# A change to a kernel

A Trainium2 kernel in raw Bass. Each change is traced through the code before it is run; then its result is given, and at the end why.

## The inputs

From the reference program:

~~~python
kernel_name = 'mk_gnn_resnorm_d4_gnn_r8_b9cd20'
~~~

The reference program's inputs, by name, type and shape:

~~~text
x: float32 [6250, 96]
src: int32 [106250]
dst: int32 [106250]
edge_attr_4: float32 [106250, 4]
edge_weight: float32 [106250]
L0_gnn_W1: float32 [96, 96]
L0_gnn_b1: float32 [96]
L0_gnn_W2: float32 [96, 96]
L0_gnn_b2: float32 [96]
L1_gnn_Wl1: float32 [96, 96]
L1_gnn_bl1: float32 [96]
L1_gnn_Wr1: float32 [96, 96]
L1_gnn_Wl2: float32 [96, 96]
L1_gnn_bl2: float32 [96]
L1_gnn_Wr2: float32 [96, 96]
L2_gnn_mlp_w: float32 [96, 192]
L2_gnn_mlp_b: float32 [96]
L3_gnn_W_node: float32 [96, 96]
L3_gnn_b_node: float32 [96]
L3_gnn_g_node: float32 [96]
L3_gnn_beta_node: float32 [96]
L3_gnn_W_edge: float32 [4, 96]
L3_gnn_b_edge: float32 [96]
L3_gnn_g_edge: float32 [96]
L3_gnn_beta_edge: float32 [96]
L3_gnn_W_msg: float32 [288, 96]
L3_gnn_b_msg: float32 [96]
L3_gnn_g_msg: float32 [96]
L3_gnn_beta_msg: float32 [96]
~~~

## The kernel

This version passes the check below. Parts that the changes do not touch are left out, as marked.

~~~python
import concourse.bass as bass
from concourse import mybir
from contextlib import ExitStack
def build(nc, x, pairs, weight_rows, edges, tails, mats_dram, rows_dram, bias_rows, cols, w_edge, out, N, E, F, FE):
    mats = list(mats_dram)
    fp32, bf16, fp16, i32 = mybir.dt.float32, mybir.dt.bfloat16, mybir.dt.float16, mybir.dt.int32
    ALU, ACT, AX = mybir.AluOpType, mybir.ActivationFunctionType, mybir.AxisListType
    P, U = 128, 8
    GE = P * U
    NG = -(-E // GE)
    NG += -NG % 4
    NT = NG * U
# ... lines 13 to 17 left out
    NCH = NB // CB
# ... lines 19 to 39 left out
    GT = GFIRST * U
# ... lines 41 to 47 left out
    with ctx:
# ... lines 49 to 125 left out
        arena = sb("arena", [P, ARENA])
# ... lines 127 to 191 left out
        ea_ring = [in_tab(n * P).bitcast(bf16)[0:KE, :].rearrange("p (g h e) -> p g h e", h=2, e=P) for _, n in EPIECE]
# ... lines 193 to 282 left out
        with nc.Block() as block:
            @block.vector
            def _(eng):
# ... lines 286 to 336 left out
                f_out = f_far[:, 0:NT - GT]
                link(nc.vector.tensor_scalar(gathB, grpB[:, GFIRST:NG], float(NODE0 - P), None, ALU.max))
                link(nc.vector.tensor_scalar(f_out, dstf[:, GT:NT], float(NODE0), 2.0 * MISS, ALU.is_lt, ALU.mult))
                link(nc.vector.tensor_tensor(f_out, f_out, dstf[:, GT:NT], ALU.add))
                by_group = f_out.rearrange("p (g u) -> p g u", u=U)
                link(nc.vector.tensor_tensor(by_group, by_group, gathB.unsqueeze(2).to_broadcast([P, NGATH, U]), ALU.subtract))
                link(nc.vector.tensor_scalar(f_out, f_out, MISS, None, ALU.min))
                link(nc.vector.tensor_copy(flat(grel), f_out))
# ... lines 345 to 413 left out
            @block.gpsimd
            def _(eng):
# ... lines 416 to 454 left out
            @block.sync
            def _(eng):
                eng.dma_start(first_i, edges["dst"][0:1, :].to_broadcast([P, FT])).then_inc(s_first, 16)
                eng.dma_start(dst_i[:, 0:FT], edges["dst"]).then_inc(s_dst, 16)
                eng.wait_ge(s_pad, 7)
                eng.dma_start(dst_i[0:RT, FT:FT + 1], tails["dst"].rearrange("(p u) -> p u", u=1)).then_inc(s_dst, 16)
                for c in range(ECH):
                    at, wide = c * ECOLS, min(ECOLS, FULL_H * P - c * ECOLS)
                    eng.dma_start(spare[c * UF4:(c + 1) * UF4, 0:wide], edges["ea"][:, at:at + wide]).then_inc(s_ea, 16)
                eng.dma_start(spare[P - UF4:P - UF4 + LAST_T * FE, ECOLS - P:ECOLS], edges["ea_last"]).then_inc(s_ea, 16)
                eng.dma_start(spare[P - UF4 + LAST_T * FE:P - UF4 + (LAST_T + 1) * FE, ECOLS - P:ECOLS - P + RT], tails["ea"]).then_inc(s_ea, 16)
                eng.dma_start(flat(idx_all[:, :, :])[:, 0:FT], edges["src"]).then_inc(s_src, 16)
                eng.dma_start(flat(idx_all[:, :, :])[0:RT, FT:FT + 1], tails["src"].rearrange("(p u) -> p u", u=1)).then_inc(s_src, 16)
                for i, name in enumerate(bias_rows):
                    eng.dma_start(brow[0:1, i, :], rows_dram[name].rearrange("(a f) -> a f", a=1)).then_inc(s_bias, 16)
                eng.dma_start(X[:, 0:NB - 1, :], x[0:(NB - 1) * P, :].rearrange("(b p) f -> p b f", p=P)).then_inc(s_w, 16)
                eng.dma_start(X[0:N - (NB - 1) * P, NB - 1, :], x[(NB - 1) * P:N, :]).then_inc(s_w, 16)
                for i, name in enumerate(mats):
                    eng.dma_start(M[0:F, i, :], mats_dram[name]).then_inc(s_w, 16)
                for name, b in BIAS_ROW.items():
                    eng.dma_start(M[F:F + 1, mats.index(name), :], rows_dram[b].rearrange("(a f) -> a f", a=1)).then_inc(s_w, 16)
                for i, name in enumerate(cols):
                    eng.dma_start(col[:, i:i + 1], rows_dram[name].rearrange("(f a) -> f a", a=1)).then_inc(s_w, 16)
                for c in range(PARTS):
                    for u in range(UH):
                        o = (c * UH + u) * FE
                        eng.dma_start(wf[o:o + FE, u, :], w_edge).then_inc(s_w, 16)
                eng.wait_ge(s_w, 16 * (2 + len(mats) + len(BIAS_ROW) + len(cols) + PARTS * UH))
                eng.wait_ge(s_src, 32)
                for part in range(3):
                    eng.wait_ge(s_act, part + 1)
                    for row in range(PARTS):
                        if E_PARTS[row] == part:
                            for c in range(ECH):
                                eng.dma_start(eaT_dram[c, row * UF4:(row + 1) * UF4, :], ea_part[part][c * UF4:(c + 1) * UF4, :]).then_inc(s_ea6, 16)
            @block.tensor
            def _(eng):
                eng.wait_ge(s_const, 7)
                eng.wait_ge(s_dve, step["groups"])
                nc.tensor.transpose(ps01[0:NG, 0, :], gmin, ident[:, :])
                nc.tensor.transpose(ps01[0:NG, 4, :], gmax, ident[:, :]).then_inc(s_pe, 1)
                eng.wait_ge(s_dve, step["spread"])
                nc.tensor.matmul(ps23[:, 0, 0:NG], spread_in[0:NG, 0, :], ident[0:NG, 0:NG], start=True, stop=True)
                nc.tensor.matmul(ps23[:, 4, 0:NG], spread_in[0:NG, 1, :], ident[0:NG, 0:NG], start=True, stop=True).then_inc(s_pe, 1)
                eng.wait_ge(s_bias, 16 * len(bias_rows))
                eng.wait_ge(s_mask, 4)
                nc.tensor.matmul(flat(ps45[:, 0:4, :])[:, 0:5 * F], ones_row[0:1, :], brow[0:1, 0:5, :].rearrange("a b f -> a (b f)"),
                                 start=True, stop=True).then_inc(s_pe, 1)
                for h in range(2):
                    for i, (name, source) in enumerate((("rel", run_c), ("src", run_d))):
                        eng.wait_ge(s_dve, step[name, h])
                        if i:
                            eng.wait_ge(s_bias, 16 * len(bias_rows) + 1)
                        for v in range(h * HV, (h + 1) * HV):
                            last = nc.tensor.transpose(bank_of(windows_ps[i], v), source[0:NVT, v * P:(v + 1) * P], ident[0:NVT, 0:NVT])
                        if h:
                            last.then_inc(s_pe, 1)
                eng.wait_ge(s_dve, step["cover"])
                for h in range(2):
                    last = nc.tensor.matmul(cover_ps, cover[0:NVT, h:h + 1], one_col[0:NVT, :], start=h == 0, stop=h == 1)
                last.then_inc(s_pe, 1)
                eng.wait_ge(s_dve, step["ok"])
                nc.tensor.matmul(ok_ps, ones_row[0:1, :], ok, start=True, stop=True).then_inc(s_pe, 1)
            @block.scalar
            def _(eng):
                eng.wait_ge(s_dve, step["first"])
                for v in range(NV):
                    if v:
                        eng.wait_ge(s_sign, v)
                    nc.scalar.activation(first_lt, first_f, ACT.Sign, bias=bound_lo[:, v:v + 1], scale=-1.0,
                                         accum_out=within[:, v:v + 1]).then_inc(s_sign, 1)
                eng.wait_ge(s_pad, 7)
                eng.wait_ge(s_ea, 16 * EA_LOADS)
                for part, source, after in ((0, ea_all, 0), (1, ea_rest, 1), (2, ea_rest, 2)):
                    if after:
                        eng.wait_ge(s_less, after)
                    nc.scalar.activation(ea_part[part], source, ACT.Copy).then_inc(s_act, 1)
                eng.wait_ge(s_pe, 3)
                nc.scalar.activation(flat(bias_all[:, :, :]), flat(ps45[:, 0:4, :])[:, 0:5 * F], ACT.Copy).then_inc(s_bias, 1)
                eng.wait_ge(s_bias, 16 * len(bias_rows) + 1)
# ... lines 535 to 565 left out
        keys_out, w_runs, ea_in = sem("keys_out"), sem("w_runs"), [sem(f"ea_in{i}") for i in range(2)]
# ... lines 567 to 578 left out
        UNITS = [(kind == 0, i) for _, kind, i in order]
# ... lines 580 to 616 left out
        def bc(ap):
            return ap.unsqueeze(2).to_broadcast([P, CB, F])
# ... lines 619 to 628 left out
        with nc.Block() as block:
            @block.sync
            def _(eng):
# ... lines 632 to 682 left out
            @block.gpsimd
            def _(eng):
# ... lines 685 to 745 left out
            @block.scalar
            def _(eng):
# ... lines 748 to 859 left out
            @block.vector
            def _(eng):
# ... lines 862 to 941 left out
                for c in range(NCH):
                    b = slice(c * CB, (c + 1) * CB)
                    nc.vector.tensor_tensor(TAB[:, b, :], X[:, b, :], bc(dinv[:, b]), ALU.mult).then_inc(rows_up, 1)
# ... lines 945 to 950 left out
                def first(r, c):
# ... lines 952 to 959 left out
                    if r == 1:
                        nc.vector.scalar_tensor_tensor(out=TAB[:, b, :], in0=got_ps, scalar=0.0, in1=bc(dinv2[:, b]),
# ... lines 962 to 964 left out
                    elif r == 2:
                        nc.vector.scalar_tensor_tensor(out=t, in0=got_ps, scalar=0.0, in1=bc(dinv[:, b]), op0=ALU.max, op1=ALU.mult).then_inc(prod_read, 1)
                        eng.wait_ge(prod_read, k + 1)
                        link(nc.vector.tensor_tensor(t, t, X[:, b, :], ALU.add))
                    else:
                        nc.vector.tensor_tensor(t, got_ps, bc(rdeg[:, b]), ALU.mult).then_inc(prod_read, 1)
# ... lines 971 to 981 left out
                def second_half(r, c):
# ... lines 983 to 987 left out
                    link(nc.vector.tensor_tensor(tt3[c % 2], tt3[c % 2], bc(s1[c % 2]), ALU.add))
                    nc.vector.tensor_tensor(X[:, b, :], tt3[c % 2], bc(v1[c % 2]), ALU.mult).then_inc(rows_up, 1)
# ... lines 990 to 1096 left out
            @block.tensor
            def _(eng):
# ... lines 1099 to 1323 left out
        v1r = [small[:, 16:16 + CB], small[:, 24:24 + CB]]
# ... lines 1325 to 1336 left out
        STEPS = []
# ... lines 1338 to 1347 left out
        assert sum(is_build for is_build, _, _ in STEPS) == NTW and TOTAL == NTW + WBLK * NB
        CLOCK = [0]
        for is_build, _, _ in STEPS:
# ... lines 1351 to 1354 left out
        BUILD_AT = {t: s for s, (is_build, t, _) in enumerate(STEPS) if is_build}
# ... lines 1356 to 1382 left out
        with nc.Block() as block:
            @block.gpsimd
            def _(eng):
                S = strays(eng)
                eng.wait_ge(stored, 16 * NCH)
                with eng.Fori(0, S) as i:
                    n = i + S * (ROUNDS - 1)
                    eng.wait_ge(l_sum, n + S)
                    nc.gpsimd.tensor_copy(l_idx_sb[:, :], flat(idx_all[:, :, :])[:, bass.ds(i % NT, 1)]).then_inc(l_idx, 1)
                    eng.wait_ge(l_idx, n + 1)
                    eng.sem_inc(loop_gate, 1)
                    eng.indirect_dma_start(
                        out=stray_row, out_offset=None, in_=table[:, :],
                        in_offset=bass.IndirectOffsetOnAxis(ap=l_idx_sb[:, 0:1], axis=0)).then_inc(ws_rows, 16)
                for k in range(NWG):
                    if k >= NROW:
                        eng.wait_ge(summed, k - NROW + 1)
                    elif k == NROW - 1:
                        eng.wait_ge(nd_bias, 1)
                    eng.sem_inc(loop_gate, 1)
                    for u in range(U):
                        eng.indirect_dma_start(
                            out=wrows[k % NROW][:, u, :], out_offset=None, in_=table[:, :],
                            in_offset=bass.IndirectOffsetOnAxis(ap=idx_all[:, WFIRST + k, u:u + 1], axis=0)).then_inc(gathered[k % NROW], 16)
            @block.sync
            def _(eng):
                for c in range(1, ECH):
                    for i, (g, n) in enumerate(EPIECE):
                        eng.wait_ge(er_ps, (c - 1) * EGC + g + n)
                        eng.dma_start(ea_ring[i].rearrange("p g h e -> p (g h e)"), eaT_dram[c, :, g * 2 * P:(g + n) * 2 * P]).then_inc(ea_in[i], 16)
                eng.wait_ge(wapplied, WBLK)
                for c in range(2):
                    eng.dma_start(ea_chunk[c][0:KE, :, :, :].rearrange("p g h e -> p (g h e)"), eaT_dram[c, :, :]).then_inc(m_ea[c], 16)
                for c in range(NCH):
                    eng.wait_ge(p_p, c + 1)
                    eng.dma_start(table[c * CW:(c + 1) * CW, :].rearrange("(b p) f -> p b f", p=P), TAB[:, c * CB:(c + 1) * CB, :]).then_inc(p_tab, 16)
            @block.scalar
            def _(eng):
# ... lines 1421 to 1464 left out
                for c in range(-1, NCH + 2):
                    if c + 1 < NCH:
                        squares(eng, ttr[(c + 1) % 3], sqr[(c + 1) % 2], c + 1)
                    if 0 <= c < NCH:
                        stddev(eng, v1r[c % 2], c)
# ... lines 1470 to 1473 left out
            @block.vector
            def _(eng):
# ... lines 1476 to 1549 left out
                for s in range(TOTAL):
                    is_build, t, _ = STEPS[s]
# ... lines 1552 to 1578 left out
                def second(c):
                    inverse(eng, Chain(eng, nd_link, c, 1), v1r[c % 2], c)
                    nc.vector.tensor_tensor(X[:, c * CB:(c + 1) * CB, :], ttr[c % 3], bc(v1r[c % 2]), ALU.mult).then_inc(nd_out, 1)
                first(0)
                for c in range(NCH):
# ... lines 1584 to 1587 left out
                    sum_squares(eng, sqr[c % 2], v1r[c % 2], c)
# ... lines 1589 to 1593 left out
            @block.tensor
            def _(eng):
# ... lines 1596 to 1796 left out
        with nc.Block() as block:
            @block.gpsimd
            def _(eng):
                K = passes(eng)
                eng.wait_ge(p_tab, 16 * NCH)
                with eng.Fori(0, K) as k:
                    for g in range(NG):
                        eng.wait_ge(q["hs"], k * NG + max(g - NROW + 3, 2))
                        if g == NROW - 1:
                            eng.wait_ge(q_pass, k + 1)
                        eng.sem_inc(loop_gate, 1)
                        for u in range(U):
                            eng.indirect_dma_start(
                                out=rows[g % NROW][:, u, :], out_offset=None, in_=table[:, :],
                                in_offset=bass.IndirectOffsetOnAxis(ap=idx_all[:, g, u:u + 1], axis=0)).then_inc(gathered[g % NROW] if g < NG - 1 else last_in[u // 2], 16)
            @block.sync
            def _(eng):
                K = passes(eng)
                eng.wait_ge(p_split, 1)
                for r in range(2):
                    eng.dma_start(qtable[NP + r * (P // 2):NP + (r + 1) * (P // 2), :], qpad[r * (P // 2):(r + 1) * (P // 2), :]).then_inc(m_q[r], 16)
                for c in range(NCH):
                    eng.wait_ge(p_split, c + 2)
                    eng.dma_start(qtable[c * CW:(c + 1) * CW, :].rearrange("(b p) f -> p b f", p=P), qst3[c % 2]).then_inc(m_q[c % 2], 16)
                for r in range(2):
                    eng.wait_ge(m_q[r], Q_STORED[r])
                eng.dma_start(aggX[F:F + 1, 0:NP], degrow.rearrange("(a b) p -> a (b p)", a=1)).then_inc(f_deg, 16)
                eng.wait_ge(f_deg, 16)
                eng.wait_ge(rows_zero, 7)
                for r in range(2):
                    eng.dma_start(qwin[r][OUT:OUT + 1, :], negative).then_inc(neg_in, 16)
                eng.wait_ge(neg_in, 32)
                with eng.Fori(0, K) as k:
                    eng.wait_ge(q_pass, k + 1)
                    eng.sem_inc(loop_gate, 1)
                    for g in range(NG):
                        at = eng.value_load(basek_i[0:1, g:g + 1], min_val=0, max_val=NP)
                        eng.wait_ge(q["pre"], k * NG + g + 1)
                        eng.dma_start(qwin[g % 2][0:WIN, :], qtable[bass.ds(at, WIN), :]).then_inc(q_win[g % 2], 16)
                        if g % EGC == EGC - 1:
                            c = g // EGC
                            eng.wait_ge(q["er"], k * NG + g + 3)
                            eng.dma_start(ea_chunk[c % 2][0:KE, :, :, :].rearrange("p g h e -> p (g h e)"), eaT_dram[(c + 2) % ECH, :, :]).then_inc(m_ea[c % 2], 16)
                    for i in range(2):
                        eng.wait_ge(m_ea[i], k * (ECH // 2 * 16) + (ECH // 2 + 1) * 16)
                        eng.sem_inc(loop_gate, 1)
            @block.scalar
            def _(eng):
# ... lines 1845 to 1919 left out
            @block.vector
            def _(eng):
# ... lines 1922 to 2060 left out
            @block.tensor
            def _(eng):
# ... lines 2063 to 2109 left out
                    def preact(g, r, half):
                        wait("ers", g)
                        wait("ohTs", g)
                        wait("hs", g - 1)
                        eng.wait_ge(q_win[r], (k * (NG // 2) + half) * 16 + 16)
                        for u in range(U):
                            nc.tensor.matmul(ps23[:, u, 0:F], big[:, u * P:(u + 1) * P], M[:, mats.index("Wfeat"), :], start=True, stop=False)
                            for part in range(3):
                                last = nc.tensor.matmul(ps23[:, u, 0:F], ohT_sb[:, u, :], qwin[r][:, part * F:(part + 1) * F],
                                                        start=False, stop=part == 2)
                        last.then_inc(q["pre"], 1)
                    def node_result(i):
                        if i == 0:
                            eng.wait_ge(nb_link, k * NB_LINKS + NB_LINKS)
                        for j, b in enumerate(range(i * NODE_TILES, min(NB, (i + 1) * NODE_TILES))):
                            last = nc.tensor.matmul(node_ps[(NODE_MM + 2 * i) % 2][:, j, :], spare[0:F + 1, b * P:(b + 1) * P], nodes_scale, start=True, stop=True)
                        return last
                    def sums(g, s):
                        r = s % 2
                        if g < NG - 1:
                            wait("relu", g)
                        if g - 2 in NODE_AT:
                            eng.wait_ge(nf_add, k * NADD + NODE_AT[g - 2] + 1)
                        wait("msq", g - 2)
                        eng.wait_ge(acc_done, k * NG + MSG0 + g + 1)
                        ps = (ps6, ps7)[r]
                        for u in range(U):
                            if g == NG - 1 and u % 2 == 0:
                                eng.wait_ge(last_relu, k * (U // 2) + (LAST_RELU0 + u // 2 + 1))
                            last = nc.tensor.matmul(ps[0:F, 0:TOT], h32[s][:, u, :], operand[s][:, u, :], start=(u == 0), stop=(u == U - 1))
                        if g == NODE_BN + 1:
                            eng.wait_ge(nb_link, k * NB_LINKS + NB_LINKS - 1)
                            last = nc.tensor.matmul(node_ps[r][0:F + 1, 0, :], node_cols, centring, start=True, stop=True)
                        if g in NODE_AT:
                            last = node_result(NODE_AT[g])
                        last.then_inc(summed, 1)
                    def step(g):
                        if g + 1 < NG:
                            preact(g + 1, (g + 1) % 2, (g + 1) // 2)
                        if g + 2 < NG:
                            operands(g + 2, (g + 2) % 4)
                        sums(g, g % 4)
                    operands(0, 0)
                    preact(0, 0, 0)
                    operands(1, 1)
                    for g in range(NG):
                        step(g)
        f_link, f_T, f_out, f_d = sem("f_link"), sem("f_T"), sem("f_out"), sem("f_d")
        f_dma, F_DMA0 = [keys_out, s_back, stored], [32, 96, 16 * NCH]
        f_read = sem("f_read")
        root0 = roots[0]
        FINAL_LINKS = BN_LINKS + 3
        ot = [big[:, 0:CB * F].rearrange("p (b f) -> p b f", f=F), big2[:, 0:CB * F].rearrange("p (b f) -> p b f", f=F), rows[2][:, 0:CB, :]]
        ttf = [work[1][:, 0:CB * F].rearrange("p (b f) -> p b f", f=F), work[2][:, 0:CB * F].rearrange("p (b f) -> p b f", f=F), rows[0][:, 0:CB, :]]
        sqf = [big3[:, 0:CB * F].rearrange("p (b f) -> p b f", f=F), rows[1][:, 0:CB, :]]
        sums_scale, scale_cols = work[3][0:F + 1, 0:F], work[3][0:F, 2 * F:3 * F + 1]
        with nc.Block() as block:
            @block.scalar
            def _(eng):
                batch_stddev(eng, 0, bn_var, bn_sd, 1)
                for c in range(-1, NCH):
                    if c + 1 < NCH:
                        squares(eng, ttf[(c + 1) % 3], sqf[(c + 1) % 2], c + 1 + root0)
                    if c >= 0:
                        stddev(eng, v1r[c % 2], c + root0)
            @block.vector
            def _(eng):
                link = Chain(eng, bn_link, EDGE_LINKS, FINAL_LINKS)
                batchnorm(eng, link, h_total, msq[:, :], E, "g_msg", "beta_msg", 0, bn_var, bn_sd, 1)
                link(nc.vector.tensor_scalar(scale_cols[:, 0:F], ident[0:F, 0:F], bcol(0), None, ALU.mult))
                link(nc.vector.tensor_copy(scale_cols[:, F:F + 1], bcol(1)))
                eng.sem_inc(f_d, 1)
                eng.wait_ge(bn_pe, 3)
                link(nc.vector.tensor_copy(sums_scale, ps6[0:F + 1, 0:F]))
                link.done()
                eng.sem_inc(f_d, 1)
                def first(c):
                    eng.wait_ge(f_T, c + 1)
                    nc.vector.tensor_tensor(ttf[c % 3], psA[c % 2][:, 0:CB, 0:F], X[:, c * CB:(c + 1) * CB, :], ALU.add).then_inc(nd_var, 1)
                    eng.wait_ge(nd_var, c + 1 + root0)
# ... lines 2190 to 2198 stand in the diff
                        eng.wait_ge(f_out, c - 1)
                    if c + 1 < NCH:
                        first(c + 1)
                    sum_squares(eng, sqf[c % 2], v1r[c % 2], c + root0)
# ... lines 2203 to 2208 stand in the diff
                nc.tensor.matmul(ps6[0:F + 1, 0:F], scale_cols, centring, start=True, stop=True).then_inc(bn_pe, 1)
                eng.wait_ge(f_d, 2)
                for c in range(NCH):
                    if c >= 2:
                        eng.wait_ge(f_read, c - 1)
                    for j in range(CB):
                        b = c * CB + j
                        last = nc.tensor.matmul(psA[c % 2][:, j, 0:F], aggX[:, b * P:(b + 1) * P], sums_scale, start=True, stop=True)
                    last.then_inc(f_T, 1)
            @block.sync
            def _(eng):
# ... lines 2220 to 2226 stand in the diff
                eng.dma_start(out[o:(NB - 1) * P, :].rearrange("(b p) f -> p b f", p=P), ot[i][:, 0:CB - 1, :]).then_inc(f_dma[i], 16)
                eng.dma_start(out[(NB - 1) * P:N, :], ot[i][0:N - (NB - 1) * P, CB - 1, :]).then_inc(f_dma[i], 16)
                eng.wait_ge(f_dma[i], F_DMA0[i] + 16 * ((NCH - 1 - i + 2) // 3) + 32)
MATS = ["L0W1", "L0W2", "L1Wl1T", "L1Wr1T", "L1Wl2T", "L1Wr2T", "L2WaT", "L2WbT", "Wnode", "Wsrc", "Wdst", "Wfeat"]
ROWS = ["L0b1", "L0b2", "L1bl1", "L1bl2", "L2b", "b_msg"]
COLS = ["b_edge", "g_edge", "beta_edge", "b_node", "g_node", "beta_node", "g_msg", "beta_msg"]
def kernel(**inputs):
    import numpy as np
    import concourse.bacc as bacc
    from concourse.bass_utils import run_bass_kernel_spmd as run
    a = {k: np.asarray(v) for k, v in inputs.items()}
    N, F = a["x"].shape
    E, FE = a["edge_attr_4"].shape
    W_msg = a["L3_gnn_W_msg"]
    mats = dict(zip(MATS, [
        a["L0_gnn_W1"], a["L0_gnn_W2"], a["L1_gnn_Wl1"].T, a["L1_gnn_Wr1"].T, a["L1_gnn_Wl2"].T, a["L1_gnn_Wr2"].T,
        a["L2_gnn_mlp_w"][:, :F].T, a["L2_gnn_mlp_w"][:, F:].T, a["L3_gnn_W_node"],
        W_msg[:F], W_msg[F:2 * F], W_msg[2 * F:]]))
    rows = {"L0b1": a["L0_gnn_b1"], "L0b2": a["L0_gnn_b2"], "L1bl1": a["L1_gnn_bl1"], "L1bl2": a["L1_gnn_bl2"],
            "L2b": a["L2_gnn_mlp_b"]}
    for part in ("edge", "node", "msg"):
        for kind in ("b", "g", "beta"):
            rows[f"{kind}_{part}"] = a[f"L3_gnn_{kind}_{part}"]
    nc = bacc.Bacc("TRN2", target_bir_lowering=False, num_devices=1)
    arrays = {}
    def given(name, array):
        array = np.ascontiguousarray(array)
        arrays[f"in_{name}"] = array
        return nc.dram_tensor(f"in_{name}", array.shape, mybir.dt.from_np(array.dtype), kind="ExternalInput").ap()
    x = given("x", a["x"])
    P = 128
    full = E // P
    edges, tails = {}, {}
    UH = 4
    whole, last = full // UH * UH, full % UH
    attr = a["edge_attr_4"]
    edges["ea"] = given("ea_tiles", attr[:whole * P].reshape(whole // UH, UH, P, FE).transpose(1, 3, 0, 2).reshape(UH * FE, whole // UH * P))
    edges["ea_last"] = given("ea_last", attr[whole * P:full * P].reshape(last, P, FE).transpose(0, 2, 1).reshape(last * FE, P))
    tails["ea"] = given("ea_tail", attr[full * P:].T)
    for name, array in (("src", a["src"]), ("dst", a["dst"]), ("ew", a["edge_weight"])):
        width = array.size // E
        edges[name] = given(f"{name}_tiles", array[:full * P].reshape(full, P, width).transpose(1, 0, 2).reshape(P, full * width))
        tails[name] = given(f"{name}_tail", array[full * P:].reshape(-1))
    pairs = given("pairs", np.stack([a["src"], a["dst"]], axis=1))
    weight_rows = given("weight_rows", a["edge_weight"].reshape(E, 1))
    mats_dram = {k: given(k, v) for k, v in mats.items()}
    rows_dram = {k: given(k, v) for k, v in rows.items()}
    w_edge = given("w_edge", a["L3_gnn_W_edge"])
    out = nc.dram_tensor("out_x", (N, F), mybir.dt.float32, kind="ExternalOutput").ap()
    build(nc, x, pairs, weight_rows, edges, tails, mats_dram, rows_dram, ROWS, COLS, w_edge, out, N, E, F, FE)
    return run(nc, [arrays], core_ids=[0]).results[0]["out_x"]
~~~

## The check

Each version is built for the chip and then run in the instruction-level simulator with its race detector on. The run must end, and the outputs must be finite and agree with the reference within bounds. A version can fail by a data race, a semaphore race, a deadlock, NaN or inf, wrong values, a read of memory that it has not written, or a refusal by the build. The simulator fills memory that was never written with NaN and refuses most reads of bytes that still belong to an earlier tile.

## Change 1, to the kernel above

~~~diff
--- before.py
+++ after.py
@@ -2190,9 +2190,9 @@
                     eng.sem_inc(f_read, 1)
                 def second(c):
                     inverse(eng, Chain(eng, f_link, c, 1), v1r[c % 2], c + root0)
-                    if c >= 3:
+                    if c == NCH - 1:
                         eng.wait_ge(f_dma[c % 3], F_DMA0[c % 3] + 16 * (c // 3))
-                    nc.vector.tensor_tensor(ot[c % 3], ttf[c % 3], bc(v1r[c % 2]), ALU.mult).then_inc(f_out, 1)
+                        nc.vector.tensor_tensor(ot[c % 3], ttf[c % 3], bc(v1r[c % 2]), ALU.mult).then_inc(f_d, 1)
                 first(0)
                 for c in range(NCH):
                     if c >= 2:
@@ -2203,6 +2203,13 @@
                     if c:
                         second(c - 1)
                 second(NCH - 1)
+            @block.gpsimd
+            def _(eng):
+                for c in range(NCH - 1):
+                    eng.wait_ge(f_link, c + 1)
+                    if c >= 3:
+                        eng.wait_ge(f_dma[c % 3], F_DMA0[c % 3] + 16 * (c // 3))
+                    nc.gpsimd.tensor_tensor(ot[c % 3], ttf[c % 3], bc(v1r[c % 2]), ALU.mult).then_inc(f_out, 1)
             @block.tensor
             def _(eng):
                 eng.wait_ge(f_d, 1)
@@ -2220,7 +2227,7 @@
                 for c in range(NCH - 1):
                     eng.wait_ge(f_out, c + 1)
                     eng.dma_start(out[c * CW:(c + 1) * CW, :].rearrange("(b p) f -> p b f", p=P), ot[c % 3]).then_inc(f_dma[c % 3], 16)
-                eng.wait_ge(f_out, NCH)
+                eng.wait_ge(f_d, 3)
                 for i in range(3):
                     eng.wait_ge(f_dma[i], F_DMA0[i] + 16 * ((NCH - 1 - i + 2) // 3))
                 o, i = (NCH - 1) * CW, (NCH - 1) % 3
~~~

### Trace

1. The hunks, in order.
   - Vector `second(c)`: the `f_dma` wait and the final multiply now run only for `c == NCH - 1`. That multiply increments `f_d` instead of `f_out`.
   - New GpSimd block: for c from 0 to NCH-2 it waits on `f_link`, and on `f_dma` for c >= 3. It then multiplies `ttf[c % 3]` by `v1r[c % 2]` into `ot[c % 3]` and increments `f_out`.
   - Sync: the wait before the last store changes from `f_out` NCH to `f_d` 3.

2. Operands on GpSimd. `ot` is `big`, `big2`, `rows[2]`; `ttf` is `work[1]`, `work[2]`, `rows[0]`; `v1r` is two slices of `small`. `rows` receives indirect DMAs and `ot` is stored by DMA, which PSUM would not permit. `psA` is read only in `first(c)`, which stays on Vector. `ALU.mult` with a broadcast input is ordinary elementwise work, each core on its own 16 partitions. No operand breaks a rule.

3. Does `f_link >= c + 1` mean `v1r[c % 2]` is finished? `inverse(eng, Chain(eng, f_link, c, 1), ...)` has base c and one link. The Chain body is left out. Its printed use is `link(...tensor_copy(sums_scale...))`, `link.done()`, `eng.sem_inc(f_d, 1)`, where TensorE consumes the result after `f_d` 2, so a link counts completion. For c=0 the value becomes 1, for c=1 it becomes 2, and for c=NCH-2 it becomes NCH-1. Each is the value GpSimd waits for.

4. Is `ttf[c % 3]` complete for GpSimd? `first(c)` increments `nd_var` on the add and waits `nd_var >= c + 1 + root0` before Vector goes on. `inverse` for c follows that, so `f_link` carries the order across.

5. Can Vector overwrite `ttf` while GpSimd reads it? Trip c=2 waits `f_out >= 1`, then `first(3)` writes slot 0, which multiply 0 read. Trip c=5 waits for 4, then `first(6)` writes slot 0, last read by multiply 3, the fourth increment. Trips 0 and 1 write fresh slots 1 and 2. The last trip has no `first`. The old wait now covers the cross-engine read.

6. What about `v1r`, with only two slots? At trip c, `sum_squares` writes `v1r[c % 2]`, last read by multiply c-2. The wait `f_out >= c - 1` stands earlier in the same trip and counts exactly that multiply. At trip 2 it is multiply 0; at the last trip it is multiply NCH-3. ScalarE's `stddev` of chunk c consumes that new sum, so it comes later still.

7. `sqf` reuse might have leaned on Vector's multiply. ScalarE issues `stddev(c - 1)` before `squares(c + 1)`. The former needs `sum_squares(c - 1)`, the last reader of `sqf[(c + 1) % 2]`. That order does not pass through the moved instruction.

8. `ot` reuse: GpSimd at c=3 waits for `f_dma[0]` at base+16, after store 0; at c=6 for base+32. The Vector write at NCH-1 keeps `F_DMA0[c % 3] + 16 * (c // 3)`, which counts all earlier stores of its slot. Store NCH-4 itself waited on `f_out >= NCH - 3`, so the GpSimd write of that slot is ordered before Vector's.

9. Could the third `f_d` increment satisfy a TensorE wait meant for 1 or 2? Vector performs two `sem_inc` calls before the chunk loop. The last multiply also depends on `f_T`, which TensorE raises only after `eng.wait_ge(f_d, 2)`. So 3 is reached only after that wait, and Sync's wait for 3 needs the multiply's own completion.

10. Counts and progress. `f_out` now ends at NCH-1; the stores ask for at most NCH-1 and Vector for at most NCH-2. Multiply 0 needs the inverse from trip 1, and Vector first waits for it in trip 2. At the last trip Vector needs multiply NCH-3, whose inverse was issued in trip NCH-2. No cycle closes. The multiplies' `f_dma` waits need only stores three chunks older.

11. Entry to the block: the first GpSimd write of `big` follows `f_link` 1, hence Vector work in this block, just where Vector's own first write stood. The sharing of SBUF ports between VectorE and GpSimd, an exclusive lock in the Trainium skill's "SBUF — State Buffer", costs time and no data.

12. The riskiest new access is GpSimd's read of `ttf` and the two-slot `v1r` while Vector runs ahead. `eng.wait_ge(f_out, c - 1)` closes the overwrite and `eng.wait_ge(f_link, c + 1)` closes the early read. The residual doubt is the unseen bodies of Chain and `inverse`. The forecast is a pass.

Verdict before the run: it passes the check (chance of passing: 88 in 100).

### Result

The version passed the check. It also gave the right result on a Trainium2 chip.

## Why change 1 passed

A near version failed with a data race:

~~~text
RaceCondition: Single-core race (core 0)
WRITE(arena) without proper synchronization with prior op READ(arena) that updates keys_out to 64, but this WRITE only waited on keys_out >= 48. The prior op is SDMA packets on HWDGE queue of SP (qSPDynamicHW) engines 0,1,2,3,4,5,6,7,8,9,10,11,12,13,14,15 (#471 on engine 0).
Prior Instruction I-53855 :  SP DMACopy wait:S[f_out]>=4 out=[dt.float32@out_x_set+258048:[[96, 128], [12288, 7], [1, 96]]] in=[dt.float32@arena_set+15936:[[20568, 128], [96, 7], [1, 96]]] queue=qSPDynamicHW mode=Copy oob_is_err=True cce_op=AluOpType.bypass single_packet=False ant_dge_precooked=True  update:S[keys_out]+=16
[cut]
~~~

From that version to this one:

~~~diff
--- before.py
+++ after.py
@@ -2192,4 +2192,5 @@
                     inverse(eng, Chain(eng, f_link, c, 1), v1r[c % 2], c + root0)
                     if c == NCH - 1:
+                        eng.wait_ge(f_dma[c % 3], F_DMA0[c % 3] + 16 * (c // 3))
                         nc.vector.tensor_tensor(ot[c % 3], ttf[c % 3], bc(v1r[c % 2]), ALU.mult).then_inc(f_d, 1)
                 first(0)
~~~

Slot reuse of `ot` is the tightest place. The Sync engine stores `ot[c % 3]` by DMA, and the slot's next multiply must not write before that store has read it. For most chunks the new GpSimd loop holds this wait. The last chunk stays on Vector and needs its own line: `eng.wait_ge(f_dma[c % 3], F_DMA0[c % 3] + 16 * (c // 3))`.

The near version lacks only that line. Its message names a store waiting for `f_out>=4`, which is c=3 in slot 0, and that store raises `keys_out` to 64 (32 + 16 * 2). The racing write had waited only for 48, the value GpSimd's c=3 wait asks for. The write is likely Vector's last multiply, at c=6, so NCH is likely 7. The kept line then asks for exactly 64.

The message supplies the rule: a write must be ordered after the DMA's read, and a wait for the value its completion reaches does that. The Trainium skill's DMA page agrees that only the full 16 shows that the DMA is done.

The other new crossings are covered too. `eng.wait_ge(f_link, c + 1)` orders GpSimd after `inverse`. `eng.wait_ge(f_out, c - 1)` stops Vector from overwriting `ttf` or `v1r` too early.

The trace in hindsight. The forecast was right. Step 8 decided it: it found that Vector's kept `f_dma` wait counts all earlier stores of its slot. Its words "GpSimd at c=3 waits for `f_dma[0]` at base+16, after store 0; at c=6 for base+32" are likely false in the second half. With NCH likely 7, GpSimd stops at c=5, and the wait for base+32, that is 64, is Vector's. The values themselves are right.

Steps 3, 4, 6 and 7 leaned on left-out bodies of Chain, `inverse`, `squares`, `stddev` and `sum_squares`. Step 2 took `work` to be in SBUF without a printed allocation. The pass settles the doubt about Chain and `inverse` for the simulator, and the separate chip run gave the right result.

To carry over. When most trips of a buffer-reusing loop move to another engine and one trip stays behind, check that the remaining trip still waits for the DMA that last read its slot, and compute the semaphore value for that trip.
